# A change to a kernel

A Trainium2 kernel in Tile for eight cores. Each change is traced through the code before it is run; then its result is given, and at the end why.

## The inputs

From the reference program:

~~~python
kernel_name = 'mk_prb_d1_jaxref_r4_ad87c6'
~~~

The reference program's inputs, by name, type and shape, before any split over the cores:

~~~text
L0_attn_x: bfloat16 [2, 2048, 256]
L0_attn_slope_rate: bfloat16 [8, 1, 1]
L0_attn_qkvu_w: bfloat16 [1024, 256]
L0_attn_qkvu_b: bfloat16 [1024]
L0_attn_out_w: bfloat16 [256, 256]
L0_attn_out_b: bfloat16 [256]
L0_attn_theta: bfloat16 [8, 1, 32]
L0_ffn_w_router: bfloat16 [256, 8]
L0_ffn_w1: bfloat16 [8, 256, 1024]
L0_ffn_b1: bfloat16 [8, 1024]
L0_ffn_w2: bfloat16 [8, 1024, 256]
L0_ffn_b2: bfloat16 [8, 256]
~~~

## The kernel

This version passes the check below.

~~~python
import contextlib
import numpy as np
import ml_dtypes
from concourse import bass, mybir
from concourse.libnrt import CoreAddress, get_dma_mask_from_physical, logical_to_physical_core_id
ACT = mybir.ActivationFunctionType
ALU = mybir.AluOpType
AX = mybir.AxisListType
F32 = mybir.dt.float32
BF16 = mybir.dt.bfloat16
F16 = mybir.dt.float16
I32 = mybir.dt.int32
GROUPS = [list(range(8))]
TWO_PI = 6.283185
HALF_PI = 1.5707963
MAGIC = 12582912.0
CAP = 96
CP = CAP + 2
NP = 512 + CAP
def input_shard_spec():
    return {"L0_attn_x": ("core_a", ("core_b", "hbm"), None)}
def _consts():
    p = np.arange(128)
    cb = np.concatenate(
        [
            np.eye(128),
            p[:, None] < p[None, :],
            np.ones((128, 128)),
            p[None, :] >= p[:, None],
            (p[:, None] // 32) == (p[None, :] // 32),
        ],
        axis=1,
    ).astype(ml_dtypes.bfloat16)
    cs = np.zeros((128, 88), np.float32)
    cs[:, 0:8] = np.arange(8)[None, :] - 8
    cs[:, 8:12] = p[:, None] + 128 * np.arange(4)[None, :]
    cs[:, 12:16] = (p[:, None] // 32) == np.arange(4)[None, :]
    e = np.arange(8)
    cs[:, 16:80] = (e[None, :] < e[:, None]).astype(np.float32).reshape(1, 64)
    cs[:, 80:88] = np.arange(8)[None, :]
    cf = np.zeros((8, 128, 5), np.float32)
    for c in range(8):
        cf[c, :, 0] = (c % 4) * 512
        for r in range(4):
            cf[c, :, 1 + r] = r < c % 4
    return cb, cs, cf.reshape(8 * 128, 5)
def kernel(tc, ins, outs):
    nc = tc.nc
    x = ins["L0_attn_x"]
    out = outs[0]
    cb_np, cs_np, cf_np = _consts()
    cb_d = nc.inline_tensor(cb_np, name="const_bf16")
    cs_d = nc.inline_tensor(cs_np, name="const_f32")
    cf_d = nc.inline_tensor(cf_np, name="const_core")
    with (
        tc.sbuf_pool(name="cst", bufs=1) as cst,
        tc.sbuf_pool(name="wrk", bufs=3) as wrk,
        tc.psum_pool(name="ps", bufs=7) as ps,
        tc.psum_pool(name="acc", bufs=1) as accp,
    ):
        def bank(dtype=F32, cols=512, name="bank"):
            return ps.tile([128, cols], dtype, name=name, tag="bank")
        with tc.manual_schedule(
            engines={mybir.EngineType.PE, mybir.EngineType.Activation, mybir.EngineType.DVE, mybir.EngineType.Pool}
        ):
            posi = cst.tile([128, 512], F32, name="posi")
            nc.gpsimd.iota(posi[:], [[1, 512]], base=0, channel_multiplier=0, allow_small_or_imprecise_dtypes=True)
            warm = cst.tile([128, 512], BF16, name="warm")
            nc.vector.memset(warm[:], 0.0)
            epsb = cst.tile([128, 1], F32, name="epsb")
            nc.vector.memset(epsb[:], 1e-5)
            eps6 = cst.tile([128, 1], F32, name="eps6")
            nc.vector.memset(eps6[:], 1e-6)
            hpi = cst.tile([128, 1], F32, name="hpi")
            nc.vector.memset(hpi[:], HALF_PI)
            x_sb = cst.tile([128, 4, 256], BF16, name="x_sb")
            nc.sync.dma_start(out=x_sb[:], in_=x[0].rearrange("(i p) c -> p i c", p=128))
            pida = nc.scalar.partition_id()
            cf = cst.tile([128, 5], F32, name="cf")
            nc.scalar.dma_start(out=cf[:], in_=cf_d[bass.ds(pida * 128, 128), :])
            theta = cst.tile([128, 2], BF16, name="theta")
            with nc.allow_non_contiguous_dma(reason="256 theta values, one per partition"):
                nc.sync.dma_start(
                    out=theta[:],
                    in_=ins["L0_attn_theta"].rearrange("h o d -> (h o d)").rearrange("(r c) -> c r", c=128),
                )
            cb = cst.tile([128, 640], BF16, name="cb")
            nc.sync.dma_start(out=cb[:], in_=cb_d[:, :])
            wq = cst.tile([128, 8, 256], BF16, name="wq")
            wq_src = ins["L0_attn_qkvu_w"].rearrange("(j p) c -> p j c", p=128)
            nc.sync.dma_start(out=wq[:, 2:6], in_=wq_src[:, 2:6])
            wr = cst.tile([128, 2, 8], BF16, name="wr")
            nc.sync.dma_start(out=wr[:], in_=ins["L0_ffn_w_router"].rearrange("(k p) e -> p k e", p=128))
            dummy = cst.tile([128, 1], F32, name="dummy")
            nc.scalar.activation(dummy[:], epsb[:], ACT.Sqrt)
            nc.sync.dma_start(out=wq[:, 0:2], in_=wq_src[:, 0:2])
            slope = cst.tile([128, 8], BF16, name="slope")
            nc.sync.dma_start(
                out=slope[:], in_=ins["L0_attn_slope_rate"].rearrange("h a b -> (a b) h").to_broadcast([128, 8])
            )
            cs_ = cst.tile([128, 88], F32, name="cs_")
            nc.sync.dma_start(out=cs_[:], in_=cs_d[:, :])
            nc.sync.dma_start(out=wq[:, 6:8], in_=wq_src[:, 6:8])
            rows = cst.tile([88, 128], BF16, name="rows")
            nc.gpsimd.dma_start(out=rows[64:72, :], in_=ins["L0_attn_qkvu_b"].rearrange("(r c) -> r c", c=128))
            nc.gpsimd.dma_start(out=rows[0:64, :], in_=ins["L0_ffn_b1"].rearrange("e (f c) -> (e f) c", c=128))
            nc.gpsimd.dma_start(out=rows[72:88, :], in_=ins["L0_ffn_b2"].rearrange("e (f c) -> (e f) c", c=128))
            queued = []
            def stream(out, in_):
                dma = nc.sync.dma_start(out=out, in_=in_)
                if len(queued) >= 3:
                    tc.add_manual_dep(
                        dma.ins,
                        queued[-3].ins.name,
                        mybir.DependencyInfo(mybir.DependencyClass.Sync, mybir.DependencyReason.DATA),
                        reason="short DMA queue",
                    )
                queued.append(dma)
            w1 = []
            w2 = []
            wo = cst.tile([128, 2, 256], BF16, name="wo")
            bv = cst.tile([128, 256], BF16, name="bv")
            bo = cst.tile([128, 256], BF16, name="bo")
            for e in range(8):
                a = cst.tile([128, 2, 1024], BF16, name=f"w1_{e}")
                stream(out=a[:], in_=ins["L0_ffn_w1"][e].rearrange("(k p) f -> p k f", p=128))
                if e == 0:
                    nc.sync.dma_start(
                        out=bv[:], in_=ins["L0_attn_qkvu_b"][512:768].unsqueeze(0).to_broadcast([128, 256])
                    )
                b = cst.tile([128, 8, 256], BF16, name=f"w2_{e}")
                stream(out=b[:], in_=ins["L0_ffn_w2"][e].rearrange("(k p) c -> p k c", p=128))
                w1.append(a)
                w2.append(b)
                if e == 1:
                    stream(out=wo[:], in_=ins["L0_attn_out_w"].rearrange("(j p) c -> p j c", p=128))
                    nc.sync.dma_start(out=bo[:], in_=ins["L0_attn_out_b"][:].unsqueeze(0).to_broadcast([128, 256]))
            ident = cb[:, 0:128]
            strictu = cb[:, 128:256]
            ones = cb[:, 256:384]
            tri = cb[:, 384:512]
            bd = cb[:, 512:640]
            iota16 = cst.tile([128, 512], F16, name="iota16")
            nc.gpsimd.iota(iota16[:], [[1, 512]], base=0, channel_multiplier=0, allow_small_or_imprecise_dtypes=True)
            ebase = cst.tile([128, 8], F32, name="ebase")
            nc.gpsimd.memset(ebase[:], float(np.float32(np.e)))
            S = accp.tile([128, 4, 128], F32, name="S")
            def warmup(n):
                for _ in range(n):
                    nc.tensor.matmul(
                        S[:].rearrange("p q c -> p (q c)"), warm[:, 0:128], warm[:], start=True, stop=True
                    )
            warmup(6)
            nc.scalar.activation(posi[:], posi[:], ACT.Identity, bias=cf[:, 0:1])
            thp = cst.tile([128, 2], F32, name="thp")
            nc.gpsimd.tensor_scalar(thp[:], theta[:], float(1.0 / (2 * np.pi)), None, ALU.mult)
            us = []
            ts = []
            for a in range(2):
                u = cst.tile([128, 512], F32, name=f"ang_u{a}")
                nc.gpsimd.tensor_scalar(u[:], posi[:], thp[:, a : a + 1], 0.0, ALU.mult, ALU.add)
                us.append(u)
                t = cst.tile([128, 512], F32, name=f"ang_t{a}")
                nc.gpsimd.tensor_scalar(t[:], posi[:], thp[:, a : a + 1], MAGIC, ALU.mult, ALU.add)
                ts.append(t)
            XG = cst.tile([128, 2, NP], BF16, name="XG")
            nc.gpsimd.memset(XG[:, :, 512:NP], 0.0)
            em1 = cst.tile([128, 8], F32, name="em1")
            nc.gpsimd.tensor_tensor(em1[:], ebase[:], slope[:], ALU.pow)
            nc.gpsimd.tensor_scalar(em1[:], em1[:], -1.0, None, ALU.add)
            em1x = cst.tile([128, 2, 4], F32, name="em1x")
            nc.gpsimd.tensor_tensor(
                em1x[:],
                em1[:].rearrange("p (a j) -> p a j", a=2),
                cs_[:, 12:16].unsqueeze(1).to_broadcast([128, 2, 4]),
                ALU.mult,
            )
            maskE = cst.tile([128, 4, 2, 128], BF16, name="maskE")
            def head_mask(h):
                nc.gpsimd.tensor_scalar(maskE[:, h % 4, h // 4, :], tri, em1[:, h : h + 1], None, ALU.mult)
            for h in (0, 4, 1):
                head_mask(h)
            YT = cst.tile([128, 2, NP], BF16, name="YT")
            base = cst.tile([128, 4, 128], BF16, name="base")
            id16 = cst.tile([128, 128], F16, name="id16")
            Sall = cst.tile([128, 8, 128], BF16, name="Sall")
            state_exchange = contextlib.ExitStack()
            cc = state_exchange.enter_context(
                tc.collective(replica_groups=GROUPS, shared_outs=[Sall[:]], sems=1)
            )
            st = cst.tile([128, 4, 6], F32, name="st")
            mv = cst.tile([128, 4, 2], F32, name="mv")
            for i in range(4):
                nc.vector.bn_stats(st[:, i, :], x_sb[:, i, :])
            for i in range(4):
                nc.vector.bn_aggr(mv[:, i, :], st[:, i, :])
            xT = cst.tile([128, 2, 512], BF16, name="xT")
            xTb = []
            for k in range(2):
                b = bank(BF16, 512)
                for i in range(4):
                    nc.tensor.transpose(b[:, i * 128 : (i + 1) * 128], x_sb[:, i, k * 128 : (k + 1) * 128], ident)
                xTb.append(b)
            nc.scalar.copy(xT[:, 0, :], xTb[0][:])
            nc.vector.tensor_copy(xT[:, 1, :], xTb[1][:])
            wT = cst.tile([128, 2, 1024], BF16, name="wT")
            def weight_group(g, eng=None):
                b = bank(BF16, 512)
                for q in range(4):
                    j, k = 2 * g + q % 2, q // 2
                    nc.tensor.transpose(b[:, q * 128 : (q + 1) * 128], wq[:, j, k * 128 : (k + 1) * 128], ident)
                if eng is None:
                    return b
                eng(wT[:, :, g * 256 : (g + 1) * 256], b[:].rearrange("p (k o) -> p k o", k=2))
            warmup(1)
            wg1 = weight_group(1)
            rstd = cst.tile([128, 4], F32, name="rstd")
            nc.scalar.activation(rstd[:], mv[:, :, 1], ACT.Sqrt, bias=epsb[:])
            nc.scalar.activation(dummy[:], epsb[:], ACT.Silu)
            nc.vector.reciprocal(rstd[:], rstd[:])
            lg = bank(F32, 512, name="lg")
            for i in range(4):
                for k in range(2):
                    nc.tensor.matmul(
                        lg[:, i * 8 : (i + 1) * 8], xT[:, k, i * 128 : (i + 1) * 128], wr[:, k, :], start=k == 0, stop=k == 1
                    )
            for k in range(2):
                nc.tensor.matmul(lg[:, 32:40], ones, wr[:, k, :], start=k == 0, stop=k == 1)
            pt = bank(BF16, 128)
            nc.tensor.transpose(pt[:, 0:88], rows[:], ident[0:88, 0:88])
            cols = cst.tile([128, 88], F32, name="cols")
            nc.scalar.copy(cols[:], pt[:, 0:88])
            nc.scalar.copy(wT[:, :, 256:512], wg1[:].rearrange("p (k o) -> p k o", k=2))
            xn = cst.tile([128, 4, 256], BF16, name="xn")
            lgs = cst.tile([128, 8], F32, name="lgs")
            L = cst.tile([128, 4, 8], F32, name="L")
            mx = cst.tile([128, 4], F32, name="mx")
            d = cst.tile([128, 4, 8], F32, name="d")
            eq = cst.tile([128, 4, 8], F32, name="eq")
            sel = cst.tile([128, 4], F32, name="sel")
            mask = cst.tile([128, 4, 8], BF16, name="mask")
            below = cst.tile([128, 4, 8], BF16, name="below")
            eidb = cs_[:, 0:8].unsqueeze(1).to_broadcast([128, 4, 8])
            def normed(i):
                nc.vector.tensor_scalar(
                    xn[:, i, :], x_sb[:, i, :], mv[:, i, 0:1], rstd[:, i : i + 1], ALU.subtract, ALU.mult
                )
            normed(0)
            nc.vector.tensor_copy(lgs[:], lg[:, 32:40])
            normed(1)
            nc.vector.tensor_tensor(
                L[:], lgs[:].unsqueeze(1).to_broadcast([128, 4, 8]), mv[:, :, 0:1].to_broadcast([128, 4, 8]), ALU.mult
            )
            normed(2)
            nc.vector.tensor_tensor(L[:], lg[:, 0:32].rearrange("p (i e) -> p i e", e=8), L[:], ALU.subtract)
            normed(3)
            nc.vector.tensor_reduce(mx[:], L[:], AX.X, ALU.max)
            nc.vector.tensor_tensor(d[:], L[:], mx[:].unsqueeze(2).to_broadcast([128, 4, 8]), ALU.subtract)
            nc.vector.scalar_tensor_tensor(eq[:], d[:], 0.0, eidb, ALU.is_ge, ALU.mult)
            wg2 = weight_group(2)
            wg0 = weight_group(0)
            warmup(1)
            xnT = cst.tile([128, 2, 512], BF16, name="xnT")
            xb = [bank(BF16, 512) for k in range(2)]
            for i in range(4):
                for k in range(2):
                    nc.tensor.transpose(xb[k][:, i * 128 : (i + 1) * 128], xn[:, i, k * 128 : (k + 1) * 128], ident)
            nc.vector.tensor_reduce(sel[:], eq[:], AX.X, ALU.min)
            nc.vector.tensor_tensor(mask[:], eidb, sel[:].unsqueeze(2).to_broadcast([128, 4, 8]), ALU.is_equal)
            nc.vector.tensor_tensor(below[:], eidb, sel[:].unsqueeze(2).to_broadcast([128, 4, 8]), ALU.is_gt)
            nc.vector.tensor_copy(xnT[:, 0, :], xb[0][:])
            nc.scalar.copy(xnT[:, 1, :], xb[1][:])
            nc.scalar.copy(wT[:, :, 512:768], wg2[:].rearrange("p (k o) -> p k o", k=2))
            nc.scalar.copy(wT[:, :, 0:256], wg0[:].rearrange("p (k o) -> p k o", k=2))
            qT = cst.tile([128, 2, 512], BF16, name="qT")
            kT = cst.tile([128, 2, 512], BF16, name="kT")
            uT = cst.tile([128, 2, 512], BF16, name="uT")
            KR = cst.tile([128, 2, 2, 512], BF16, name="KR")
            QR = cst.tile([128, 2, 2, 512], BF16, name="QR")
            sn = cst.tile([128, 2, 512], BF16, name="sn")
            cs = cst.tile([128, 2, 512], BF16, name="cs")
            V = cst.tile([128, 4, 256], BF16, name="V")
            def project(dst, j, a, func):
                b = bank()
                for k in range(2):
                    nc.tensor.matmul(
                        b[:], wT[:, k, (j + a) * 128 : (j + a + 1) * 128], xnT[:, k, :], start=k == 0, stop=k == 1
                    )
                nc.scalar.activation(dst[:, a, :], b[:], func, bias=cols[:, 64 + j + a : 65 + j + a])
            def reduced(a):
                t = ts[a]
                f = ts[a]
                nc.vector.scalar_tensor_tensor(f[:], t[:], MAGIC, us[a][:], ALU.subtract, ALU.subtract)
                return f
            def magnitude(a, f):
                nc.vector.tensor_scalar(us[a][:].bitcast(I32), f[:].bitcast(I32), 0x7FFFFFFF, None, ALU.bitwise_and)
            def cosine(a):
                nc.scalar.activation(cs[:, a, :], us[a][:], ACT.Sin, bias=hpi[:], scale=-TWO_PI)
            def vbank(i2):
                b = bank()
                for i in range(2):
                    for k in range(2):
                        nc.tensor.matmul(
                            b[:, i * 256 : (i + 1) * 256],
                            xnT[:, k, (2 * i2 + i) * 128 : (2 * i2 + i + 1) * 128],
                            wT[:, k, 512:768],
                            start=k == 0,
                            stop=k == 1,
                        )
                return b
            def vout(i2, b):
                nc.vector.tensor_tensor(
                    V[:, 2 * i2 : 2 * i2 + 2, :],
                    b[:].rearrange("p (i c) -> p i c", i=2),
                    bv[:].unsqueeze(1).to_broadcast([128, 2, 256]),
                    ALU.add,
                )
            def rotate(dst, src, a, s, eng=None):
                (eng or nc.vector).tensor_tensor(dst[:, a, s, :], src[:, a, :], (sn if s else cs)[:, a, :], ALU.mult)
            wg3 = weight_group(3)
            rk = bank(F32, 512, name="rk")
            for jj in range(4):
                nc.tensor.matmul(rk[:, 32:40], ones, below[:, jj, :], start=jj == 0, stop=jj == 3)
            for jj in range(4):
                nc.tensor.matmul(
                    rk[:, 0:32],
                    ones,
                    below[:, jj, :].unsqueeze(1).to_broadcast([128, 4, 8]),
                    start=jj == 0,
                    stop=False,
                    skip_group_check=True,
                )
            for i in range(4):
                for jj in range(i + 1):
                    nc.tensor.matmul(
                        rk[:, i * 8 : (i + 1) * 8],
                        strictu if jj == i else ones,
                        mask[:, jj, :],
                        start=False,
                        stop=jj == i,
                        skip_group_check=True,
                    )
            f0 = reduced(0)
            project(kT, 2, 0, ACT.Silu)
            nc.scalar.activation(sn[:, 0, :], f0[:], ACT.Sin, scale=TWO_PI)
            project(kT, 2, 1, ACT.Silu)
            rm = cst.tile([128, 4, 8], F32, name="rm")
            nc.vector.tensor_tensor(rm[:], rk[:, 0:32].rearrange("p (i e) -> p i e", e=8), mask[:], ALU.mult)
            slot = cst.tile([128, 4], F32, name="slot")
            nc.vector.tensor_reduce(slot[:], rm[:], AX.X, ALU.add)
            offi = cst.tile([128, 8], I32, name="offi")
            nc.vector.tensor_copy(offi[:], rk[:, 32:40])
            G = cst.tile([128, 4, 512], BF16, name="G")
            for i in range(4):
                nc.vector.tensor_scalar(G[:, i, :], iota16[:], slot[:, i : i + 1], None, ALU.is_equal)
            magnitude(0, f0)
            f1 = reduced(1)
            nc.scalar.copy(wT[:, :, 768:1024], wg3[:].rearrange("p (k o) -> p k o", k=2))
            xgb = [bank(name=f"xg{k}") for k in range(2)]
            for i in range(4):
                for k in range(2):
                    nc.tensor.matmul(
                        xgb[k][:], xn[:, i, k * 128 : (k + 1) * 128], G[:, i, :], start=i == 0, stop=i == 3
                    )
            nc.vector.tensor_copy(XG[:, 0, 0:512], xgb[0][:])
            nc.scalar.copy(XG[:, 1, 0:512], xgb[1][:])
            magnitude(1, f1)
            v0 = vbank(0)
            cosine(0)
            nc.scalar.activation(sn[:, 1, :], f1[:], ACT.Sin, scale=TWO_PI)
            v1 = vbank(1)
            em1p = cst.tile([128, 2], F32, name="em1p")
            nc.vector.tensor_reduce(em1p[:], em1x[:], AX.X, ALU.add)
            for s in (1, 0):
                rotate(KR, kT, 0, s)
            slot16 = cst.tile([128, 4], F16, name="slot16")
            nc.vector.tensor_copy(slot16[:], slot[:])
            negb = cst.tile([128, 64], F32, name="negb")
            nc.vector.tensor_scalar(negb[:], cols[:, 0:64], -1.0, None, ALU.mult)
            hTb = []
            for r in range(3):
                t = cst.tile([128, 8, CP], BF16, name=f"hT{r}")
                nc.vector.memset(t[:, :, CAP : CAP + 1], 0.0)
                hTb.append(t)
            XE = []
            offr = {}
            XE.append(XG[:, :, 0:CAP])
            def window_at(e):
                offr[e] = nc.values_load(
                    offi[0:1, e : e + 1],
                    engines=[mybir.EngineType.Pool],
                    min_val=0,
                    max_val=512,
                    skip_runtime_bounds_check_because="a prefix sum of the counts of 512 tokens",
                )
            def window(e):
                t = cst.tile([128, 2, CAP], BF16, name=f"XE{e}")
                nc.gpsimd.tensor_copy(t[:], XG[:, :, bass.ds(offr[e], CAP)])
                XE.append(t)
            def layer1(e, all_act=False):
                hT = hTb[e % 3]
                for g in range(2):
                    hb = bank(cols=4 * CAP)
                    for f in range(4):
                        ft = g * 4 + f
                        for k in range(2):
                            nc.tensor.matmul(
                                hb[:, f * CAP : (f + 1) * CAP],
                                w1[e][:, k, ft * 128 : (ft + 1) * 128],
                                XE[e][:, k, 0:CAP],
                                start=k == 0,
                                stop=k == 1,
                            )
                    if g == 0 or all_act:
                        if g:
                            nc.vector.memset(hT[:, 4:8, CAP : CAP + 1], 0.0)
                        for f in range(4):
                            ft = g * 4 + f
                            nc.scalar.activation(
                                hT[:, ft, 0:CAP],
                                hb[:, f * CAP : (f + 1) * CAP],
                                ACT.Relu,
                                bias=cols[:, e * 8 + ft : e * 8 + ft + 1],
                            )
                    else:
                        nc.vector.tensor_copy(hT[:, 4:8, CAP], cols[:, e * 8 + 4 : e * 8 + 8])
                        nc.vector.tensor_tensor(
                            hT[:, 4:8, 0:CAP],
                            hb[:].rearrange("p (f n) -> p f n", f=4),
                            negb[:, e * 8 + 4 : e * 8 + 8].unsqueeze(2).to_broadcast([128, 4, CAP]),
                            ALU.max,
                        )
            yes = []
            def layer2(e, on_act=False):
                hT = hTb[e % 3]
                yb = bank(cols=2 * CP, name="yb")
                for c in range(2):
                    for ft in range(8):
                        nc.tensor.matmul(
                            yb[:, c * CP : c * CP + CAP + 1],
                            w2[e][:, ft, c * 128 : (c + 1) * 128],
                            hT[:, ft, 0 : CAP + 1],
                            start=ft == 0,
                            stop=ft == 7,
                        )
                yv = yb[:].rearrange("p (c n) -> p c n", c=2)
                yc = wrk.tile([128, 2], F32, name="yc", bufs=2)
                nc.vector.tensor_tensor(yc[:], yv[:, :, CAP], cols[:, 72 + 2 * e : 74 + 2 * e], ALU.add)
                last = e == 7
                if last:
                    place = nc.values_load(
                        offi[0:1, e : e + 1],
                        engines=[mybir.EngineType.DVE],
                        min_val=0,
                        max_val=512,
                        skip_runtime_bounds_check_because="a prefix sum of the counts of 512 tokens",
                    )
                    dst = YT[:, :, bass.ds(place, CAP)]
                elif e == 0:
                    dst = YT[:, :, 0:CAP]
                    yes.append(None)
                else:
                    ye = cst.tile([128, 2, CAP], BF16, name=f"ye{e}")
                    dst = ye[:]
                    yes.append(ye)
                if on_act:
                    for c in range(2):
                        nc.scalar.activation(dst[:, c, :], yv[:, c, 0:CAP], ACT.Identity, bias=yc[:, c : c + 1])
                else:
                    nc.vector.tensor_tensor(
                        dst, yv[:, :, 0:CAP], yc[:].unsqueeze(2).to_broadcast([128, 2, CAP]), ALU.add
                    )
            def place_rows(e):
                nc.gpsimd.tensor_copy(YT[:, :, bass.ds(offr[e], CAP)], yes[e][:])
            for e in range(1, 4):
                window_at(e)
            for e in range(1, 3):
                window(e)
            bdm = cst.tile([128, 2, 128], BF16, name="bdm")
            for a in range(2):
                nc.gpsimd.tensor_scalar(bdm[:, a, :], bd, em1p[:, a : a + 1], None, ALU.mult)
            window(3)
            for e in range(4, 8):
                window_at(e)
                window(e)
            nc.gpsimd.tensor_tensor(d[:], d[:], rstd[:].unsqueeze(2).to_broadcast([128, 4, 8]), ALU.mult)
            for h in (5, 2, 6, 3, 7):
                head_mask(h)
            kt = cst.tile([128, 4, 4, 128], BF16, name="kt")
            def ktrans(i, eng):
                b = bank(BF16, 512)
                for q in range(4):
                    nc.tensor.transpose(b[:, q * 128 : (q + 1) * 128], KR[:, q // 2, q % 2, i * 128 : (i + 1) * 128], ident)
                eng(kt[:, i].rearrange("p q c -> p (q c)"), b[:])
            Ac = cst.tile([128, 3, 4, 128], BF16, name="Ac")
            def state_step(i):
                for q in range(4):
                    nc.tensor.matmul(
                        S[:, q, :],
                        kt[:, i, q, :],
                        V[:, i, (q // 2) * 128 : (q // 2) * 128 + 128],
                        start=i == 0 and q == 0,
                        stop=True,
                        skip_group_check=True,
                    )
                if i < 3:
                    nc.vector.tensor_tensor(
                        Ac[:, i].rearrange("p (a s) c -> p a s c", a=2),
                        S[:].rearrange("p (a s) c -> p a s c", a=2),
                        bdm[:].unsqueeze(2).to_broadcast([128, 2, 2, 128]),
                        ALU.mult,
                    )
            layer1(0)
            cosine(1)
            layer1(1)
            for s in (1, 0):
                rotate(KR, kT, 1, s)
            vout(0, v0)
            vout(1, v1)
            layer2(0)
            ktrans(0, nc.scalar.copy)
            ktrans(1, nc.scalar.copy)
            ktrans(2, nc.vector.tensor_copy)
            ktrans(3, nc.vector.tensor_copy)
            project(qT, 0, 0, ACT.Silu)
            project(qT, 0, 1, ACT.Silu)
            state_step(0)
            layer1(2)
            state_step(1)
            layer2(1, True)
            state_step(2)
            layer1(3)
            state_step(3)
            for s in (1, 0):
                rotate(QR, qT, 1, s, nc.gpsimd)
            nc.gpsimd.memset(base[:], 0.0)
            nc.gpsimd.tensor_copy(id16[:], ident)
            Sm = cst.tile([128, 4, 32], BF16, name="Sm")
            for j in range(4):
                nc.vector.tensor_copy(
                    Sm[32 * j : 32 * j + 32], S[32 * j : 32 * j + 32, :, 32 * j : 32 * j + 32]
                )
            for s in (1, 0):
                rotate(QR, qT, 0, s)
            (recv,) = cc.sems
            inc = cc.remote_dma_broadcast_einops(
                Sall[:], Sm[:].rearrange("p q c -> p (q c)"), remote_sem=recv, repeat="R p f -> S p R f"
            )
            coef = cst.tile([128, 4, 2], F32, name="coef")
            nc.gpsimd.tensor_tensor(
                coef[:],
                cf[:, 1:5].unsqueeze(2).to_broadcast([128, 4, 2]),
                em1p[:].unsqueeze(1).to_broadcast([128, 4, 2]),
                ALU.mult,
            )
            nc.gpsimd.tensor_scalar(coef[:], coef[:], 1.0, 1.0, ALU.mult, ALU.add)
            Em = cst.tile([128, 4, 4, 2, 128], BF16, name="Em")
            def energies(c2):
                eb = [bank(name=f"eb{j}") for j in range(4)]
                for c in range(2):
                    for a in range(2):
                        for s in range(2):
                            for j in range(4):
                                i = 2 * c2 + c
                                sl = slice(i * 128, (i + 1) * 128)
                                pp = slice(32 * j, 32 * j + 32)
                                o = (c * 2 + a) * 128
                                nc.tensor.matmul(
                                    eb[j][:, o : o + 128], KR[pp, a, s, sl], QR[pp, a, s, sl], start=s == 0, stop=s == 1
                                )
                for j in range(4):
                    nc.vector.tensor_tensor(
                        Em[:, j, 2 * c2 : 2 * c2 + 2],
                        eb[j][:].rearrange("p (c a n) -> p c a n", c=2, a=2),
                        maskE[:, j].unsqueeze(1).to_broadcast([128, 2, 2, 128]),
                        ALU.mult,
                    )
            sr = bank(F32, 512, name="sr")
            for i in range(4):
                nc.tensor.matmul(
                    sr[:, i * 128 : (i + 1) * 128],
                    slot16[:, i : i + 1].to_broadcast([128, 128]),
                    id16[:],
                    start=True,
                    stop=True,
                )
            th = cst.tile([128, 4, 8], F32, name="th")
            nc.scalar.activation(th[:], d[:], ACT.Tanh, scale=0.5)
            nc.scalar.activation(dummy[:], epsb[:], ACT.Sqrt)
            srow = cst.tile([128, 512], F16, name="srow")
            nc.scalar.copy(srow[:], sr[:])
            layer2(2, True)
            GT = cst.tile([128, 4, 512], BF16, name="GT")
            for s in range(4):
                (nc.gpsimd if s < 2 else nc.vector).tensor_scalar(
                    GT[:, s, :], srow[:], cs_[:, 8 + s : 9 + s], None, ALU.is_equal
                )
            layer1(4)
            energies(0)
            woT = cst.tile([128, 2, 256], BF16, name="woT")
            b = bank(BF16, 512)
            for q in range(4):
                j, k = q % 2, q // 2
                nc.tensor.transpose(b[:, q * 128 : (q + 1) * 128], wo[:, j, k * 128 : (k + 1) * 128], ident)
            nc.scalar.copy(woT[:], b[:].rearrange("p (k o) -> p k o", k=2))
            project(uT, 6, 0, ACT.Identity)
            project(uT, 6, 1, ACT.Identity)
            layer2(3, True)
            cc.wait_inc(recv, inc, acquire=[Sall[:]])
            state_exchange.close()
            mine = [cst.tile([128, 256], BF16, name=f"mine{i}") for i in range(4)]
            every = [cst.tile([128, 8, 256], BF16, name=f"every{i}") for i in range(4)]
            out_exchange = contextlib.ExitStack()
            cc = out_exchange.enter_context(
                tc.collective(replica_groups=GROUPS, shared_outs=[t[:] for t in every], sems=4)
            )
            batch = nc.gpsimd.partition_id() // 4
            prod = cst.tile([128, 4, 4, 32], F32, name="prod")
            nc.gpsimd.tensor_tensor(
                prod[:].rearrange("p r (a s) c -> p (r a) (s c)", a=2),
                Sall[:, bass.ds(batch * 4, 4), :].rearrange("p r (a f) -> p (r a) f", a=2),
                coef[:].rearrange("p r a -> p (r a)").unsqueeze(2).to_broadcast([128, 8, 64]),
                ALU.mult,
            )
            nc.gpsimd.tensor_tensor(prod[:, 0:2], prod[:, 0:2], prod[:, 2:4], ALU.add)
            nc.gpsimd.tensor_tensor(prod[:, 0], prod[:, 0], prod[:, 1], ALU.add)
            for j in range(4):
                nc.gpsimd.tensor_copy(
                    base[32 * j : 32 * j + 32, :, 32 * j : 32 * j + 32], prod[32 * j : 32 * j + 32, 0]
                )
            yT = cst.tile([128, 4, 2, 128], BF16, name="yT")
            sq = cst.tile([128, 4, 2, 128], BF16, name="sq")
            ra = cst.tile([128, 4], F32, name="ra")
            t1 = cst.tile([128, 4, 256], F32, name="t1")
            def attention(i, out=True):
                sl = slice(i * 128, (i + 1) * 128)
                ob = bank(cols=256, name="ob")
                before = Ac[:, i - 1] if i else base
                for a in range(2):
                    for j in range(4):
                        nc.tensor.matmul(
                            ob[32 * j : 32 * j + 32, a * 128 : (a + 1) * 128],
                            V[:, i, a * 128 + 32 * j : a * 128 + 32 * j + 32],
                            Em[:, j, i, a, :],
                            start=a == 0,
                            stop=True,
                            skip_group_check=True,
                        )
                for a in range(2):
                    for s in range(2):
                        nc.tensor.matmul(
                            ob[:, a * 128 : (a + 1) * 128],
                            before[:, a * 2 + s, :],
                            QR[:, a, s, sl],
                            start=False,
                            stop=True,
                            skip_group_check=True,
                        )
                if out:
                    weighted(i, ob)
                return ob
            def weighted(i, ob):
                sl = slice(i * 128, (i + 1) * 128)
                ov = ob[:].rearrange("p (a n) -> p a n", a=2)
                nc.vector.tensor_tensor(yT[:, i], ov, uT[:, :, sl], ALU.mult)
                nc.scalar.activation(sq[:, i], ov, ACT.Square)
            def project_out(i):
                pb = bank(name="pb")
                for a in range(2):
                    nc.tensor.matmul(pb[:, 0:256], yT[:, i, a, :], woT[:, a, :], start=a == 0, stop=a == 1)
                return pb
            def mean_squares():
                mb = bank(name="mb")
                for i in range(4):
                    for a in range(2):
                        nc.tensor.matmul(mb[:, i : i + 1], sq[:, i, a, :], ones[:, 0:1], start=a == 0, stop=a == 1)
                nc.scalar.activation(ra[:], mb[:, 0:4], ACT.Sqrt, bias=eps6[:], scale=1.0 / 256)
            def residual(i, pb):
                nc.vector.scalar_tensor_tensor(
                    t1[:, i, :], pb[:, 0:256], ra[:, i : i + 1], xo[:, i, :], ALU.mult, ALU.add
                )
            layer1(5, True)
            energies(1)
            layer2(4, True)
            for e in range(1, 5):
                place_rows(e)
            for i in range(3):
                nc.vector.tensor_tensor(Ac[:, i], Ac[:, i], base[:], ALU.add)
            xo = cst.tile([128, 4, 256], F32, name="xo")
            for i in range(4):
                nc.gpsimd.tensor_tensor(xo[:, i, :], x_sb[:, i, :], bo[:], ALU.add)
            layer1(6)
            attention(0)
            layer2(5, True)
            den = cst.tile([128, 4, 8], F32, name="den")
            nc.vector.tensor_scalar(den[:], th[:], -1.0, 1.0, ALU.mult, ALU.add)
            nc.vector.reciprocal(den[:], den[:])
            nc.vector.scalar_tensor_tensor(th[:], th[:], 1.0, den[:], ALU.add, ALU.mult)
            gate = cst.tile([128, 4], F32, name="gate")
            nc.vector.tensor_reduce(gate[:], th[:], AX.X, ALU.add)
            nc.vector.reciprocal(gate[:], gate[:])
            place_rows(5)
            attention(1)
            layer1(7)
            attention(2)
            layer2(6, True)
            place_rows(6)
            attention(3)
            layer2(7)
            mean_squares()
            pb0 = project_out(0)
            pb1 = project_out(1)
            nc.vector.reciprocal(ra[:], ra[:])
            residual(0, pb0)
            Y = cst.tile([128, 4, 256], BF16, name="Y")
            for s in range(4):
                b = bank(BF16, 256)
                for c in range(2):
                    nc.tensor.transpose(b[:, c * 128 : (c + 1) * 128], YT[:, c, s * 128 : (s + 1) * 128], ident)
                (nc.scalar.copy if s % 2 else nc.vector.tensor_copy)(Y[:, s, :], b[:])
            def finish(i):
                mo = bank(name="mo")
                for s in range(4):
                    nc.tensor.matmul(
                        mo[:, 0:256], GT[:, s, i * 128 : (i + 1) * 128], Y[:, s, :], start=s == 0, stop=s == 3
                    )
                nc.vector.scalar_tensor_tensor(
                    mine[i][:], mo[:, 0:256], gate[:, i : i + 1], t1[:, i, :], ALU.mult, ALU.add
                )
            finish(0)
            residual(1, pb1)
            pb2 = project_out(2)
            finish(1)
            residual(2, pb2)
            pb3 = project_out(3)
            finish(2)
            residual(3, pb3)
            finish(3)
            with out_exchange:
                for arm in tc.SwitchCoreId([mybir.EngineType.Pool], n=256):
                    rank = arm.logical % 8
                    node4 = arm.node_id_4
                    me = logical_to_physical_core_id(arm.logical, node4)
                    others = [logical_to_physical_core_id(arm.logical - rank + r, node4) for r in range(8)]
                    masks = [get_dma_mask_from_physical(p, others[0]) for p in others]
                    if rank == 0:
                        cc.wait_entry_barrier(synchronizes=[t[:] for t in every])
                        for i in range(4):
                            cc.wait_inc(
                                cc.sems[i], sum(bin(m).count("1") for m in masks[1:]), acquire=[every[i][:]]
                            )
                    else:
                        to = CoreAddress.from_physical(others[0])
                        for i in range(4):
                            cc.remote_dma(
                                every[i][:, rank, :],
                                mine[i][:],
                                remote_sem=cc.sems[i],
                                pid=to.pnc,
                                routing_id=to.rid,
                                dma_engine_mask=masks[rank],
                            )
            pid = nc.sync.partition_id()
            ov = out.rearrange("b n c -> (b n) c").rearrange("(r i p) c -> p i r c", r=8, i=4)
            with tc.If(pid == 0):
                for i in range(4):
                    nc.sync.dma_start(out=ov[:, i, 0], in_=mine[i][:])
                    if i:
                        nc.sync.dma_start(out=ov[:, i - 1, 1:8], in_=every[i - 1][:, 1:8, :])
                nc.sync.dma_start(out=ov[:, 3, 1:8], in_=every[3][:, 1:8, :])
~~~

## The check

Each version is built for the chip and then run in the instruction-level simulator with its race detector on. The run must end, and the outputs must be finite and agree with the reference within bounds. A version can fail by a data race, a semaphore race, a deadlock, NaN or inf, wrong values, a read of memory that it has not written, or a refusal by the build. The simulator fills memory that was never written with NaN and refuses most reads of bytes that still belong to an earlier tile. Tile gives a tile its slot at its first write; tiles of one tag take their slots in the order in which the code first writes them, while other ready work may be reordered; a deadlock over slots is found when the kernel is built.

## Change 1, to the kernel above

~~~diff
--- before.py
+++ after.py
@@ -446,17 +446,7 @@
                 yv = yb[:].rearrange("p (c n) -> p c n", c=2)
                 yc = wrk.tile([128, 2], F32, name="yc", bufs=2)
                 nc.vector.tensor_tensor(yc[:], yv[:, :, CAP], cols[:, 72 + 2 * e : 74 + 2 * e], ALU.add)
-                last = e == 7
-                if last:
-                    place = nc.values_load(
-                        offi[0:1, e : e + 1],
-                        engines=[mybir.EngineType.DVE],
-                        min_val=0,
-                        max_val=512,
-                        skip_runtime_bounds_check_because="a prefix sum of the counts of 512 tokens",
-                    )
-                    dst = YT[:, :, bass.ds(place, CAP)]
-                elif e == 0:
+                if e == 0:
                     dst = YT[:, :, 0:CAP]
                     yes.append(None)
                 else:
@@ -470,6 +460,29 @@
                     nc.vector.tensor_tensor(
                         dst, yv[:, :, 0:CAP], yc[:].unsqueeze(2).to_broadcast([128, 2, CAP]), ALU.add
                     )
+            def layer2_last():
+                place = nc.values_load(
+                    offi[0:1, 7:8],
+                    engines=[mybir.EngineType.DVE],
+                    min_val=0,
+                    max_val=512,
+                    skip_runtime_bounds_check_because="a prefix sum of the counts of 512 tokens",
+                )
+                for c in range(2):
+                    yb = bank(cols=CP, name=f"yl{c}")
+                    for ft in range(8):
+                        nc.tensor.matmul(
+                            yb[:, 0 : CAP + 1],
+                            w2[7][:, ft, c * 128 : (c + 1) * 128],
+                            hTb[1][:, ft, 0 : CAP + 1],
+                            start=ft == 0,
+                            stop=ft == 7,
+                        )
+                    yc = wrk.tile([128, 2], F32, name="yc", bufs=2)
+                    nc.vector.tensor_tensor(
+                        yc[:, 0:1], yb[:, CAP : CAP + 1], cols[:, 86 + c : 87 + c], ALU.add
+                    )
+                    nc.vector.tensor_scalar(YT[:, c, bass.ds(place, CAP)], yb[:, 0:CAP], yc[:, 0:1], None, ALU.add)
             def place_rows(e):
                 nc.gpsimd.tensor_copy(YT[:, :, bass.ds(offr[e], CAP)], yes[e][:])
             for e in range(1, 4):
@@ -518,6 +531,7 @@
             vout(0, v0)
             vout(1, v1)
             layer2(0)
+            layer1(2)
             ktrans(0, nc.scalar.copy)
             ktrans(1, nc.scalar.copy)
             ktrans(2, nc.vector.tensor_copy)
@@ -525,11 +539,11 @@
             project(qT, 0, 0, ACT.Silu)
             project(qT, 0, 1, ACT.Silu)
             state_step(0)
-            layer1(2)
+            layer2(1, True)
             state_step(1)
-            layer2(1, True)
+            layer1(3)
             state_step(2)
-            layer1(3)
+            layer2(2, True)
             state_step(3)
             for s in (1, 0):
                 rotate(QR, qT, 1, s, nc.gpsimd)
@@ -589,7 +603,6 @@
             nc.scalar.activation(dummy[:], epsb[:], ACT.Sqrt)
             srow = cst.tile([128, 512], F16, name="srow")
             nc.scalar.copy(srow[:], sr[:])
-            layer2(2, True)
             GT = cst.tile([128, 4, 512], BF16, name="GT")
             for s in range(4):
                 (nc.gpsimd if s < 2 else nc.vector).tensor_scalar(
@@ -691,7 +704,9 @@
                 nc.gpsimd.tensor_tensor(xo[:, i, :], x_sb[:, i, :], bo[:], ALU.add)
             layer1(6)
             attention(0)
+            layer1(7)
             layer2(5, True)
+            place_rows(5)
             den = cst.tile([128, 4, 8], F32, name="den")
             nc.vector.tensor_scalar(den[:], th[:], -1.0, 1.0, ALU.mult, ALU.add)
             nc.vector.reciprocal(den[:], den[:])
@@ -699,24 +714,24 @@
             gate = cst.tile([128, 4], F32, name="gate")
             nc.vector.tensor_reduce(gate[:], th[:], AX.X, ALU.add)
             nc.vector.reciprocal(gate[:], gate[:])
-            place_rows(5)
             attention(1)
-            layer1(7)
-            attention(2)
             layer2(6, True)
             place_rows(6)
+            attention(2)
             attention(3)
-            layer2(7)
+            layer2_last()
             mean_squares()
             pb0 = project_out(0)
             pb1 = project_out(1)
-            nc.vector.reciprocal(ra[:], ra[:])
-            residual(0, pb0)
             Y = cst.tile([128, 4, 256], BF16, name="Y")
+            ybk = [bank(BF16, 256) for s in range(4)]
+            for c in range(2):
+                for s in range(4):
+                    nc.tensor.transpose(
+                        ybk[s][:, c * 128 : (c + 1) * 128], YT[:, c, s * 128 : (s + 1) * 128], ident
+                    )
             for s in range(4):
-                b = bank(BF16, 256)
-                for c in range(2):
-                    nc.tensor.transpose(b[:, c * 128 : (c + 1) * 128], YT[:, c, s * 128 : (s + 1) * 128], ident)
+                b = ybk[s]
                 (nc.scalar.copy if s % 2 else nc.vector.tensor_copy)(Y[:, s, :], b[:])
             def finish(i):
                 mo = bank(name="mo")
~~~

### Trace

1. The hunks in order.
   - `layer2` loses its `e == 7` branch.
   - `layer2_last()` is new. It uses two PSUM tiles `yl0`, `yl1` under tag `bank`, tag `yc` with `bufs=2`, `hTb[1]`, `w2[7]`, `cols[86:88]` and a DVE register for the place.
   - `layer1(2)` moves up to just after `layer2(0)`. The `state_step` calls now alternate with `layer2(1, True)`, `layer1(3)` and `layer2(2, True)`.
   - The old `layer2(2, True)` after `srow` goes.
   - `layer1(7)` moves up between `attention(0)` and `layer2(5, True)`. `place_rows(5)` moves up before `den`.
   - `layer2(6, True)` and `place_rows(6)` now precede `attention(2)`. `layer2_last()` replaces `layer2(7)`.
   - `nc.vector.reciprocal(ra[:], ra[:])` and `residual(0, pb0)` are removed. The Y transposes now use four banks `ybk`, with the `c` loop outermost.

2. Are the indices of `layer2_last` right? For expert 7 the old bias slice was `cols[:, 72 + 2 * e : 74 + 2 * e]`, which is 86:88. The new one is `86 + c : 87 + c`, giving 86 and then 87. The old `hTb[e % 3]` is `hTb[1]`, as in the new code. The matmul output is columns 0..96 of a 98-column fp32 tile, 392 bytes, within one 2 KiB bank. These agree.

3. Operands of the new DVE instructions. `yc[:, 0:1]` is written and then read as the `[128, 1]` fp32 scalar; column 1 is neither written nor read. Each instruction has one PSUM tensor input, `yb`; the other add operand is `cols` in SBUF. The output `YT` is in SBUF. The Trainium skill allows VectorE at most one PSUM tensor input, so these are legal.

4. Does a moved `layer1` overwrite an `hTb` buffer that is still needed?
   - Buffer 2: `layer1(2)`, `layer2(2, True)`, `layer1(5, True)`, `layer2(5, True)`.
   - Buffer 0: `layer2(0)` precedes `layer1(3)`; `layer2(3, True)` precedes `layer1(6)`; `layer2(6, True)` follows.
   - Buffer 1: `layer2(1, True)` precedes `layer1(4)`; `layer2(4, True)` precedes `layer1(7)`; `layer2_last()` follows.
   - In each buffer every reader is traced before the next writer, so the tracked dependencies carry the order.

5. Column CAP of those buffers. `layer1(5, True)` resets columns for groups 4:8 with `nc.vector.memset(hT[:, 4:8, CAP : CAP + 1], 0.0)`. `layer1(7)` rewrites them through `nc.vector.tensor_copy(hT[:, 4:8, CAP], cols[...])`. Groups 0:4 keep the initial zero. Nothing stale remains.

6. Sources for the moved work. `layer1(2)` and `layer1(3)` read `XE[2]` and `XE[3]`, both appended by `window` calls traced before `layer1(0)`. `layer1(7)` reads `XE[7]`, from the loop `for e in range(4, 8)`. `yes[2]` comes from `layer2(2, True)`, now earlier, and `place_rows(2)` runs much later. `yes[5]` and `yes[6]` are filled before their `place_rows`.

7. Order of the overlapping windows in YT. The passes are 0, then 1 to 4, then 5, then 6, then `layer2_last` at `place`. Each later window must overwrite the tail of the one before. `place_rows(6)` is traced before `layer2_last()`, and both touch `YT` at register-held offsets. Experts stay in ascending order.

8. Do the bank slots hold, with seven available? At the end the first writes are `yl0`, `yl1`, `mb`, `pb0`, `pb1`, and then four `ybk`.
   - The `yl` tiles are freed by the DVE adds.
   - `mb` is freed by the ACT Sqrt.
   - The worst late set is `mb`, `pb0`, `pb1` and four `ybk`, which is seven.
   - The `ybk` tiles are freed by the Y copies, which need only their own transposes. `finish(0)` then takes a slot.
   - `pb0` no longer has a reader, so it can be released after its matmuls. No cycle appears here.

9. Early banks. `v0` and `v1` stay live until `vout(0, v0)` and `vout(1, v1)`, both before `layer2(0)` and the moved `layer1(2)`. `ktrans` banks are evacuated by ACT and DVE without waiting on later PE work. `state_step` uses the separate `accp` bank. That group closes.

10. The removed block: where else is `ra` inverted, and where is `t1[:, 0, :]` written? `residual` is the only writer of `t1`, by `t1[:, i, :]`. After the change the calls left are `residual(1, pb1)`, `residual(2, pb2)` and `residual(3, pb3)`. The last hunk runs from the `gate` lines to `def finish(i)` and `mo = bank(name="mo")`. It adds neither the reciprocal nor the call for 0, and no later hunk exists.

11. Following the first trip. `finish(0)` executes `nc.vector.scalar_tensor_tensor(mine[i][:], mo[:, 0:256], gate[:, i : i + 1], t1[:, i, :], ALU.mult, ALU.add)` with `i = 0`. It reads 256 fp32 values per partition of `t1[:, 0, :]`, 1 KiB, which no instruction ever writes. It is also the first access to `t1` at all: `residual(1, pb1)`, the first write to any part of the tile, comes after it in code. Since a tile gets its slot at its first write, this read precedes even the slot. If it were let through, it would meet the NaN fill and carry NaN to `mine[0]` and the output.

12. The middle and last trips, `finish(1)` to `finish(3)`, read written slices, but `residual` multiplies by `ra`. `ra` is now only the result of `nc.scalar.activation(ra[:], mb[:, 0:4], ACT.Sqrt, ...)`, the RMS itself rather than its inverse. Those rows would be scaled by the RMS instead of divided by it, so they would be finite but wrong. This second fault comes later than the read in step 11.

13. Weighing. The reordering of layers, banks and windows closes. Two lines were lost from the tail. The unwritten read of `t1[:, 0, :]` in `finish(0)` is certain on every schedule and is met before any comparison of outputs. The missing reciprocal ranks second, and NaN in the output is only a consequence of the first fault. The forecast is a failure by a read of memory that was never written.

Verdict before the run: it reads memory that it has not written, or goes out of bounds (chance of passing: 2 in 100).

### Result

The version read memory that it had not written, or went out of bounds.

~~~text
concourse.bass_interp.WorkerFailure: Worker process crashed during simulation: 1 (exit code 1), 2 (exit code 1), 3 (exit code 1), 5 (exit code 1), 6 (exit code 1), 7 (exit code 1), 8 (exit code 1)
Worker 1 raised RuntimeError: Attempt to read data for sbuf tensor t1_833 (id: 125) accessed memory that's uninitialized
(The other workers' errors are in this exception's `raised`, and on stderr.)
~~~

## Trying a fix

Steps 10 and 11 found this fault: the message's `t1_833` is the tile `t1`, whose slice 0 `finish(0)` reads although `residual(0, pb0)` was deleted. Step 12 names the second lost line, the reciprocal of `ra`, which the same hunk removed and which the repair restores too.

~~~diff
--- before.py
+++ after.py
@@ -724,4 +724,6 @@
             pb0 = project_out(0)
             pb1 = project_out(1)
+            nc.vector.reciprocal(ra[:], ra[:])
+            residual(0, pb0)
             Y = cst.tile([128, 4, 256], BF16, name="Y")
             ybk = [bank(BF16, 256) for s in range(4)]
~~~

The two restored lines write `t1[:, 0, :]` before `finish(0)` and make `ra` the inverse before every `residual`. `mb`, `pb0`, `pb1` and four `ybk` tiles fill the seven slots, and both restored DVE instructions need only PE and ACT work traced earlier, so no cycle over slots arises. The remaining risk is a fault in the reordered layers or in `layer2_last` that the crash hid; the trace's checks of buffers and windows make that small. Chance of passing: 88 in 100.

The patched version passed the check.

The pass confirms that the two restored lines cure the fault and that the reordered layers, the four `ybk` banks and `layer2_last` hold in the simulator; the patched version was not run on a chip, and no run tested a hunk alone. The reciprocal was restored together with the residual, so no run showed its absence as wrong values. The reasoning before the run left out one source: `residual(0, pb0)` also reads `xo[:, 0, :]`, which `nc.gpsimd.tensor_tensor` writes on Pool; that write is traced earlier too, so the conclusion about slots stands. The patch gives up only the removal of those two lines.

## Why change 1 failed

The deciding rule, that a read needs an earlier write, comes from the check's statement and the message. Before the change `residual(0, pb0)`, traced ahead of `finish(0)`, supplied that write, and the reciprocal ahead of it supplied the inverse for all four residuals.

A chip would be harmed too (not run): by the code, `mine[0]` would add whatever bytes lay there and lose the attention and input term, and the attention term of the other rows would be scaled by an uninverted `ra`.

The trace in hindsight. The forecast was right, and steps 10 and 11 decided it. Step 12 speaks loosely: `ra` scales only the attention term of those rows, not the input term `xo`. The recount agrees: 256 fp32 values are 1 KiB, and `mb`, `pb0`, `pb1` and four `ybk` tiles make seven. The second fault, in step 12, is real in the code but was not reached by the run; the patched version restores the reciprocal. Its pass, with every other hunk kept, settles at the build the doubts over bank slots and in the simulator those over `hTb` reuse, the window order in `YT` and the split `layer2_last`, for the hunks together.

To carry over. When a change rewrites a stretch of code to reorder it, list each removed call and check that it reappears or that other code now does its work, above all where a helper writes one slice per call and a later loop reads all the slices.
